# A change to a kernel

A Trainium2 kernel in raw Bass. Each change is traced through the code before it is run; then its result is given, and at the end why.

## The inputs

From the reference program:

~~~python
kernel_name = 'mk_xattn_ffn_d2_seqx_r4_6a32d1'
~~~

The reference program's inputs, by name, type and shape:

~~~text
x: float32 [2, 1024, 256]
ctx_1024: float32 [2, 154, 256]
fside_BxSxS2_0: float32 [2, 1024, 154]
mask_BxSxS2_ik0: int32 [2, 1024, 154]
L0_xattn_wq: float32 [256, 256]
L0_xattn_bq: float32 [256]
L0_xattn_wk: float32 [256, 256]
L0_xattn_bk: float32 [256]
L0_xattn_wv: float32 [256, 256]
L0_xattn_bv: float32 [256]
L0_xattn_wo: float32 [256, 256]
L0_xattn_bo: float32 [256]
L0_ffn_gate_w: float32 [8, 256]
L0_ffn_wg: float32 [8, 1024, 256]
L0_ffn_wu: float32 [8, 1024, 256]
L0_ffn_wd: float32 [8, 256, 1024]
L1_xattn_Wq: float32 [256, 256]
L1_xattn_bq: float32 [256]
L1_xattn_Wk: float32 [256, 256]
L1_xattn_bk: float32 [256]
L1_xattn_Wv: float32 [256, 256]
L1_xattn_bv: float32 [256]
L1_xattn_beta_risk: float32 []
L1_xattn_beta_prio: float32 []
L1_xattn_beta_impl: float32 []
L1_ffn_Wg: float32 [8, 256]
L1_ffn_W1: float32 [8, 256, 1024]
L1_ffn_W2: float32 [8, 512, 256]
~~~

## The kernel

This version passes the check below. Parts that the changes do not touch are left out, as marked.

~~~python
from contextlib import ExitStack
import concourse.bass as bass
from concourse import mybir
ALU = mybir.AluOpType
ACT = mybir.ActivationFunctionType
AX = mybir.AxisListType.X
F32, F16, BF16 = mybir.dt.float32, mybir.dt.float16, mybir.dt.bfloat16
I32, U32 = mybir.dt.int32, mybir.dt.uint32
P = 128
D = 256
KC = D // P
H = 16
DK = D // H
B = 2
E = 8
TOP = 2
N = 2048
NT = N // P
GT = 4
NG = NT // GT
GW = GT * P
SK = 154
KM = P
KR = SK - KM
QW = 32
VW = 2 * DK + 1
PENALTY = -1e30
BLK = 256
REGION = N + BLK
MAXBLK = N * TOP // BLK + E
AHEAD = MAXBLK + 2
TB_ROW, TB_PAD = 16, 48
TB_PACKED = 64
PACK = 32
CH = 1024
STAGES = 3
FAR = 1 << 20
EPS = 1e-5
class Chain:
    def __init__(self, eng, sem):
        self.eng, self.sem, self.n = eng, sem, 0
    def __call__(self, ins):
        self.n += 1
        ins.then_inc(self.sem, 1)
    def settle(self):
        self.eng.wait_ge(self.sem, self.n)
def two_layers(nc, a, out):
    with ExitStack() as ctx:
        def sb(name, shape, dt=F32):
            return ctx.enter_context(nc.sbuf_tensor(name, shape, dt))
        sems = {}
        def S(name):
            if name not in sems:
                sems[name] = ctx.enter_context(nc.semaphore(name))
            return sems[name]
        ps = ctx.enter_context(nc.psum_tensor("ps", [P, 8, 512], F32))
        psh = ps[:, :, :].bitcast(F16)
        psb = ps[:, :, :].bitcast(BF16)
        rows = nc.dram_tensor("rows", (E * REGION, 2 * D), F16, kind="Internal").ap()
        results = nc.dram_tensor("results", (MAXBLK * BLK, D), F32, kind="Internal").ap()
        WS = 6144
        probs = sb("probs", [P, 2 * 20 * GW], F16)
        keys = sb("keys", [P, B * 2 * H * SK], F16)
        expo = sb("expo", [P, 2 * 4 * GW], F16)
        queries = sb("queries", [P, 2 * KC * GW], F16)
        inbox = sb("inbox", [P, 2 * 2 * 1664], F16)
        heads = sb("heads", [P, 2 * 2048], F16)
        def part(arena, at, shape, dt=F32, rows=P):
            size = 1
            for n in shape[1:]:
                size *= n
            width = size * (1 if dt in (F16, BF16) else 2)
            v = arena[0:rows, at:at + width]
            if dt != F16:
                v = v.bitcast(dt)
            if len(shape) > 2:
                names = "abcdef"[:len(shape) - 1]
                v = v.rearrange("p (" + " ".join(names) + ") -> p " + " ".join(names), **dict(zip(names[1:], shape[2:])))
            return v, at + width
# ... lines 80 to 95 left out
        le = sb("le", [P, 8, 8])
        x = sb("x", [P, NT, D])
        ctxT, at = part(probs, 0, [P, B, KC, SK])
        ctxR, at = part(probs, at, [P, B, KC, 4, QW])
        w_sb = {n: sb("w_" + n, [P, KC, D]) for n in ("wq", "wo", "Wq")}
        for n in ("wk", "wv", "Wk", "Wv"):
            w_sb[n], at = part(probs, at, [P, KC, D])
        v_tmp, at = part(probs, at, [P, D])
        v_hl, at = part(probs, at, [P, 2, D], F16)
        k_parts = [part(probs, at, [P, KC, 2, SK], F16)[0], part(heads, 0, [P, KC, 2, SK], F16)[0]]
        bcol = {n: sb("b_" + n, [P, KC]) for n in ("bq", "bk", "Bq", "Bk")}
        brow = {n: sb("b_" + n, [P, D]) for n in ("bv", "bo", "Bv")}
        gate = [sb("gate0", [P, KC, E]), sb("gate1", [P, KC, E])]
        betas = sb("betas", [P, 4])
        phi, keys_at = part(keys, 0, [P, NT, SK])
        mask_raw, at = part(inbox, 0, [P, GT, SK], I32)
        maskT_raw, at = part(inbox, at, [P, GW], I32)
        maskR_raw, at = part(inbox, at, [QW, GW], I32, rows=QW)
        pen = sb("pen", [P, NT, SK], BF16)
        penT = sb("penT", [P, NG, GW], BF16)
        penR = sb("penR", [QW, NG, GW], BF16)
        k_blk, _ = part(keys, 0, [P, B, 2, H, SK], F16)
        k_rem = sb("k_rem", [P, B, 2, H, QW], F16)
        v_ext = sb("v_ext", [P, B, H, VW], F16)
        v_rem = sb("v_rem", [P, B, 4, 4, VW], F16)
        k1T = sb("k1T", [P, B, KC, SK])
        v1m = sb("v1m", [P, B, D])
        v1r = sb("v1r", [QW, B, D])
        stats = sb("stats", [P, GT, 6])
        mv = {c: sb("mv_" + c, [P, GT, 2]) for c in ("a0", "r0", "a1", "r1")}
        ve = sb("ve", [P, GT])
        ry = {c: sb("ry_" + c, [P, GT]) for c in ("a0", "r0", "a1", "r1")}
        rt = sb("rt", [P, GT])
        xln = sb("xln", [P, GT, D])
        xlr = sb("xlr", [P, GT, D])
        xT = sb("xT", [P, KC, GW])
        xTr = sb("xTr", [P, KC, GW])
# ... lines 133 to 137 left out
        e_ring, _ = part(expo, 0, [P, 4, GW])
        p_hi, at = part(probs, 0, [P, 20, GW], F16)
        p_lo, _ = part(probs, at, [P, 20, GW], F16)
        o_lo, at = part(heads, 0, [P, 2, 8, DK])
        o_sum, at = part(heads, at, [P, 2, 8, DK])
        o_n, at = part(heads, at, [P, 2, D])
        rden = sb("rden", [P, 2, 8])
        oT, at = part(heads, at, [P, 2, D])
        xo, at = part(heads, at, [P, D])
        att, at = part(expo, 0, [P, GT, SK])
        pT, at = part(expo, at, [P, GW])
        pTr, at = part(expo, at, [QW, GW], rows=QW)
        mx1 = sb("mx1", [P, GT])
        den1 = sb("den1", [P, GT])
        rd1 = sb("rd1", [P, GT])
        q1T, _ = part(queries, 0, [P, KC, GW])
        passed, at = part(queries, 0, [1, AHEAD, E], rows=1)
        skipped, at = part(queries, at, [1, E], rows=1)
        row_of, at = part(queries, at, [1, AHEAD], rows=1)
        in_use, at = part(queries, at, [1, AHEAD], rows=1)
        first_block, at = part(queries, at, [1, E], rows=1)
        room, at = part(queries, at, [1, E], rows=1)
        xp = sb("xp", [P, GT, 2 * D], F16)
        lg = sb("lg", [P, GT, E])
        mx8 = sb("mx8", [P, GT, 8])
        ix8 = sb("ix8", [P, GT, 8], U32)
        dv = sb("dv", [P, GT])
        ev = sb("ev", [P, GT])
        dn = sb("dn", [P, GT])
        sel = sb("sel", [P, GT, E])
        selb = sb("selb", [P, GT, E], BF16)
        cum = sb("cum", [P, GT + 1, E])
        cumb = sb("cumb", [P, GT + 1, E], BF16)
        ohp = sb("ohp", [P, NT, TOP, E])
        posk = sb("posk", [P, GT, TOP])
        drop = sb("drop", [P, GT, TOP])
        slotf = sb("slotf", [P, NT, TOP])
        idxf = sb("idxf", [P, NT, TOP])
        oh = sb("oh", [P, NT, TOP, E])
        pos_kept = sb("pos_kept", [P, NT, TOP])
        weight = sb("weight", [P, NT, TOP])
        slot_s = sb("slot_s", [P, NT, TOP], I32)
        slot_g = sb("slot_g", [P, NT, TOP], I32)
        cnt = sb("cnt", [P, E])
        over = sb("over", [P, E, 7])
# ... lines 183 to 187 left out
        stage, _ = part(inbox, 0, [P, STAGES, CH])
# ... lines 189 to 197 left out
        yb, keys_at = part(keys, keys_at, [P, 2, D])
        gb, _ = part(heads, 0, [P, GT, TOP, D])
        class Layer:
            pass
        L = [Layer(), Layer()]
        for n, l in enumerate(L):
# ... lines 204 to 207 left out
            l.pairs = l.hc // 2
            l.cap = (N, N * TOP * 5 // 4 // E)[n]
            l.act = (ACT.Silu, ACT.Gelu)[n]
            l.gate_col = lambda kc, c, n=n: (kc * 1024 + c * P)
# ... lines 212 to 214 left out
        L[0].chunks = [(a[w], 1024 * i, 2048 * n + 1024 * i) for n, w in enumerate(("wg", "wu", "wd")) for i in range(2)]
        L[1].chunks = [(a["W1"], 0, 0), (a["W1"], 1024, 1024), (a["W2"], 0, 2048)]
        def wait_counted(eng, sem, value):
            eng.wait_ge(sem, value)
            eng.sem_inc(S("counted"), 1)
        block = ctx.enter_context(nc.Block())
        @block.sync
        def _(sp):
# ... lines 223 to 238 left out
            for g in range(NG):
# ... lines 240 to 243 left out
                sp.dma_start(maskT_raw[:, :], a["maskT"][b, 0:KM, q0:q0 + GW]).then_inc(S("ld_mask"), 16)
                sp.dma_start(maskR_raw[0:KR, :], a["maskT"][b, KM:SK, q0:q0 + GW]).then_inc(S("ld_mask"), 16)
            for n in range(3):
                sp.dma_start(betas[:, n:n + 1], a["betas"][n].unsqueeze(0).broadcast_to([P, 1])).then_inc(S("ld_phi"), 16)
# ... lines 248 to 251 left out
            def fetch(l, e, n):
                src, col, _ = l.chunks[n]
                k = len(l.chunks)
                if isinstance(e, int):
                    if e * k + n >= STAGES:
                        sp.wait_ge(S(f"w_ready{l.n}"), e * k + n - STAGES + 1)
                    w = src[e]
                else:
                    sp.wait_ge(S(f"w_ready{l.n}"), e * k + n - STAGES + 1)
                    w = src[bass.ds(e, 1), :, :].rearrange("e p n -> (e p) n")
                sp.dma_start(stage[:, n % STAGES, :], w[:, col:col + CH]).then_inc(S(f"staged{l.n}_{n}"), 16)
            def clear_padding(l):
                def clear(e, signal):
                    row = sp.value_load(table[l.n][0:1, bass.ds(e + TB_PAD, 1)], min_val=0, max_val=E * REGION - BLK)
                    sp.dma_start(rows[bass.ds(row, BLK), :].rearrange("(p s) d -> p (s d)", p=P),
                                 zeros[:, :].bitcast(F16)).then_inc(S(signal), 16)
                sp.wait_ge(S(l.r + "_table"), 1)
                clear(0, l.r + "_padded_first")
                with sp.Fori(1, E) as e:
                    clear(e, l.r + "_padded")
# ... lines 272 to 288 left out
            with sp.Fori(2, E) as e:
                for n in range(len(L[1].chunks)):
                    fetch(L[1], e, n)
            for t in range(NT):
                sp.wait_ge(S("r1_x"), t + 1)
                sp.dma_start(out[t * P:(t + 1) * P, :], x[:, t, :]).then_inc(S("stored"), 16)
            sp.wait_ge(S("stored"), 16 * NT)
        @block.gpsimd
        def _(pool):
# ... lines 298 to 312 left out
            ch.settle()
            ch(pool.tensor_scalar(thr[:, :], iota8[:, 1:8], float(BLK), None, ALU.mult))
            pool.memset(penR[:, :, :], PENALTY).then_inc(S("consts"), 1)
            ch(pool.memset(ctxR[:, :, :, :, :], 0.0))
# ... lines 317 to 321 left out
            for g in range(NG):
                pool.wait_ge(S("ld_mask"), 48 * (g + 1))
                if g == 0:
                    pool.wait_ge(S("consts"), 1)
                pool.tensor_scalar(pen[:, g * GT:(g + 1) * GT, :], mask_raw[:, :, :], 0.0, PENALTY, ALU.is_equal, ALU.mult).then_inc(S("mask_used"), 1)
                pool.tensor_scalar(penT[:, g, :], maskT_raw[:, :], 0.0, PENALTY, ALU.is_equal, ALU.mult).then_inc(S("mask_used"), 1)
                pool.tensor_scalar(penR[0:KR, g, :], maskR_raw[0:KR, :], 0.0, PENALTY, ALU.is_equal, ALU.mult).then_inc(S("mask_used"), 1)
            def low_parts(l, e, slot, chunks):
                k = len(l.chunks)
                for n in chunks:
                    at = l.chunks[n][2]
                    pool.wait_ge(S(f"w_hi{l.n}"), e * k + n + 1)
                    pool.tensor_tensor(w_hl[slot][:, 1, at:at + CH], stage[:, n % STAGES, :], w_hl[slot][:, 0, at:at + CH],
                                       ALU.subtract).then_inc(S(f"w_ready{l.n}"), 1)
            def rest_of_experts(l):
                low_parts(l, 1, 1, range(len(l.chunks)))
                with pool.Fori(1, E // 2) as pr:
                    for slot in range(2):
                        low_parts(l, pr * 2 + slot, slot, range(len(l.chunks)))
            def scatter(l, g):
                r = l.r
                pool.wait_ge(S(r + "_xp"), g + 1)
                pool.wait_ge(S(r + "_slot"), g + 1)
                for t in range(GT):
                    for k in range(TOP):
                        pool.indirect_dma_start(
                            out=rows, out_offset=bass.IndirectOffsetOnAxis(ap=slot_s[:, g * GT + t, k:k + 1], axis=0),
                            in_=xp[:, t, :], in_offset=None, bounds_check=E * REGION - 1,
                            oob_is_err=False).then_inc(S(r + "_scattered"), 16)
            def results_stored(l):
                r = l.r
                total = pool.value_load(table[l.n][0:1, 8:9], min_val=1, max_val=MAXBLK)
                wait_counted(pool, S(r + "_stored"), total * 16 + 16)
                if l.n == 0:
                    pool.wait_ge(S("results_zero"), 16 * (MAXBLK * BLK // (P * 8)))
            def gather(l, g):
                r = l.r
                for t in range(g * GT, (g + 1) * GT):
                    if t >= GT:
                        pool.wait_ge(S(r + "_x"), t - GT + 1)
                    for k in range(TOP):
                        pool.indirect_dma_start(
                            out=gb[:, t % GT, k, :], out_offset=None, in_=results,
                            in_offset=bass.IndirectOffsetOnAxis(ap=slot_g[:, t, k:k + 1], axis=0),
                            bounds_check=MAXBLK * BLK - 1, oob_is_err=False).then_inc(S(f"{r}_gathered{t % GT}"), 16)
            def normalise(c, g, dst, roots):
                pool.wait_ge(S(c + "_root"), roots)
                for t in range(GT):
                    ins = pool.tensor_scalar(dst[:, t, :], x[:, g * GT + t, :], mv[c][:, t, 0:1], ry[c][:, t:t + 1], ALU.subtract, ALU.mult)
                    if t < GT - 1:
                        ch(ins)
                ins.then_inc(S(c + "_ln"), 1)
            def split_rows(g):
                pool.wait_ge(S("r0_ln"), g + 1)
                if g:
                    pool.wait_ge(S("r0_scattered"), 16 * GT * TOP * g)
                ch(pool.tensor_copy(xp[:, :, 0:D], xlr[:, :, :]))
                ch.settle()
                pool.tensor_tensor(xp[:, :, D:2 * D], xlr[:, :, :], xp[:, :, 0:D], ALU.subtract).then_inc(S("r0_xp"), 1)
            k0 = len(L[0].chunks)
            for g in range(NG):
                if g:
                    if g >= 2:
                        pool.wait_ge(S("r0_xT_ps"), g - 1)
                        pool.wait_ge(S("r0_xp"), g - 1)
                    normalise("r0", g - 1, xlr, g)
                if g + 1 < NG:
                    pool.wait_ge(S("a0_xT_ps"), g + 1)
                    normalise("a0", g + 1, xln, g + 2)
                if g:
                    split_rows(g - 1)
                if 1 <= g <= 2:
                    low_parts(L[0], 0, 0, range((g - 1) * STAGES, g * STAGES))
                if g:
# ... lines 396 to 401 left out
            ch.settle()
            ch(pool.tensor_tensor(betas[:, 3:4], betas[:, 3:4], betas[:, 2:3], ALU.subtract))
            ch.settle()
            pool.tensor_scalar(phi[:, :, :], phi[:, :, :], betas[:, 3:4], None, ALU.mult).then_inc(S("phi_set"), 1)
            results_stored(L[0])
            gather(L[0], 0)
# ... lines 408 to 419 left out
        def _(pe):
            def mm(o, l, r, start, stop, **kw):
                return pe.matmul(o, l, r, start=start, stop=stop, **kw)
            pe.wait_ge(S("ld_kv"), 13 * 16)
            pe.wait_ge(S("ctx_rep"), 1)
            for bank, wn in ((0, "wk"), (2, "Wk")):
                for b in range(B):
                    for oc in range(KC):
                        for kc in range(KC):
                            last = mm(ps[:, bank + b, oc * SK:(oc + 1) * SK], w_sb[wn][:, kc, oc * P:(oc + 1) * P], ctxT[:, b, kc, :], kc == 0, kc == 1)
                last.then_inc(S("kv_ps"), 1)
            for bank, wn in ((4, "wv"), (6, "Wv")):
                for b in range(B):
                    for kc in range(KC):
                        mm(ps[:, bank, b * D:(b + 1) * D], ctxT[:, b, kc, 0:KM], w_sb[wn][:, kc, :], kc == 0, kc == 1)
                    for kc in range(KC):
                        rest, rows_of = (ctxR[:, b, kc, :, :].rearrange("p a j -> p (a j)"), P) if bank == 4 else (ctxT[:, b, kc, KM:SK], KR)
                        last = mm(ps[0:rows_of, bank + 1, b * D:(b + 1) * D], rest, w_sb[wn][:, kc, :], kc == 0, kc == 1)
                last.then_inc(S("kv_ps"), 1)
            pe.wait_ge(S("ld_w"), 5 * 16)
            def turn(c, g, src, bank=0):
                pe.wait_ge(S(c + "_ln"), g + 1)
                for kc in range(KC):
                    for t in range(GT):
                        last = pe.transpose(ps[:, bank + kc, t * P:(t + 1) * P], src[:, t, kc * P:(kc + 1) * P], ident[:, :])
                last.then_inc(S(c + "_xT_ps"), 1)
            def project_q(c, g, w):
                pe.wait_ge(S(c + "_xT"), g + 1)
                for oc in range(KC):
                    for kc in range(KC):
                        last = mm(ps[:, 2 + oc, :], w[:, kc, oc * P:(oc + 1) * P], xT[:, kc, :], kc == 0, kc == 1)
                last.then_inc(S(c + "_q_ps"), 1)
            def score_max(g):
# ... lines 453 to 456 left out
                for n in range(12):
                    t, h0 = n // 3, (n % 3) * 6
                    if n == 4 and g >= 2:
                        route_positions(L[0], g - 2)
                    if n == 1:
                        pe.wait_ge(S("a0_qlo"), 2 * (g + 1))
# ... lines 463 to 474 left out
            def turn_max(g):
                pe.wait_ge(S("a0_nm"), g + 1)
                for t in range(GT):
                    last = pe.transpose(psb[0:32, 0, t * P:(t + 1) * P], nm[:, t, :], identb[:, :])
                last.then_inc(S("a0_mT_ps"), 1)
            def scores(g):
# ... lines 481 to 484 left out
                for u in range(20):
# ... lines 486 to 507 left out
                    mm(o, lp, rp, False, False)
                    mm(o, who, nmT[:, :], False, True).then_inc(S("a0_st"), 1)
            def weigh_values(g, t):
                b, at = g // 2, 6 - 2 * (t % 2)
# ... lines 512 to 527 left out
            def turn_out(g, t):
                n = 4 * g + t
                pe.wait_ge(S("a0_on"), n + 1)
                if t == 0:
                    pe.wait_ge(S("a0_mx"), 12 * min(g + 2, NG))
                if n >= 2:
                    pe.wait_ge(S("a0_oT"), n - 1)
                for kc in range(KC):
                    last = pe.transpose(ps[:, t % 2, kc * P:(kc + 1) * P], o_n[:, t % 2, kc * P:(kc + 1) * P], ident[:, :])
                last.then_inc(S("a0_oT_ps"), 1)
            def project_out(g, t):
                n = 4 * g + t
                pe.wait_ge(S("a0_oT"), n + 1)
                if n >= 2:
                    pe.wait_ge(S("a0_x"), n - 1)
                for kc in range(KC):
                    last = mm(ps[:, 2 + t % 2, 0:D], oT[:, t % 2, kc * P:(kc + 1) * P], w_sb["wo"][:, kc, :], kc == 0, kc == 1)
                last.then_inc(S("a0_op_ps"), 1)
            def route_logits(l, g):
                pe.wait_ge(S(l.r + "_xT"), g + 1)
                for t in range(GT):
                    for kc in range(KC):
                        last = mm(ps[:, l.bank, t * E:(t + 1) * E], xTr[:, kc, t * P:(t + 1) * P], gate[l.n][:, kc, :], kc == 0, kc == 1)
                last.then_inc(S(l.r + "_lg_ps"), 1)
            def route_positions(l, g):
                pe.wait_ge(S(l.r + "_sel"), g + 1)
                o = ps[:, l.bank + 1, 0:GT * E]
                mm(o, earlier[:, :], selb[:, :, :].rearrange("p t e -> p (t e)"), True, False)
                mm(o, onesb[:, :], cumb[:, 0:GT, :].rearrange("p t e -> p (t e)"), False, True).then_inc(S(l.r + "_pos_ps"), 1)
            def route_counts(l):
                pe.wait_ge(S(l.r + "_slot"), NG)
                mm(ps[:, l.bank + 1, 0:E], onesb[:, :], cumb[:, GT, :], True, True).then_inc(S(l.r + "_cnt_ps"), 1)
# ... lines 560 to 565 left out
            for g in range(NG):
# ... lines 567 to 574 left out
                for t in range(GT + 2):
# ... lines 576 to 579 left out
                    if t >= 2:
                        project_out(g, t - 2)
            pe.wait_ge(S("a0_x"), NT)
            turn("r0", NG - 1, xlr)
            route_logits(L[0], NG - 1)
            route_positions(L[0], NG - 1)
            route_counts(L[0])
            def experts(l):
                r, tb, pairs = l.r, table[l.n], l.pairs
                def turn_block(g):
                    pe.wait_ge(S(r + "_xraw"), g * 16 + 16)
                    for hf in range(2):
                        for part in range(4):
                            last = pe.transpose(psh[:, 6, part * BLK + hf * P:part * BLK + (hf + 1) * P],
                                                x_raw[:, hf, part * P:(part + 1) * P], identh[:, :])
                    last.then_inc(S(r + "_xbT_ps"), 1)
                def one_block(g, wh, wl, width):
                    pe.wait_ge(S(r + "_xbT"), g + 1)
                    for j in range(pairs):
                        pe.wait_ge(S(r + "_h32"), g * pairs + j + 1)
                        for which, col in enumerate((l.gate_col, l.up_col)):
                            for i in range(2):
                                o = ps[:, 2 * (j % 2) + which, i * BLK:i * BLK + width]
                                for kc in range(KC):
                                    at = col(kc, 2 * j + i)
                                    mm(o, wh[:, at:at + P], xbT[:, 0, kc, 0:width], kc == 0, False)
                                    mm(o, wh[:, at:at + P], xbT[:, 1, kc, 0:width], False, False)
                                    last = mm(o, wl[:, at:at + P], xbT[:, 0, kc, 0:width], False, kc == 1)
                            last.then_inc(S(r + "_gu_ps"), 1)
                    turn_block(g + 1)
                    pe.wait_ge(S(r + "_y"), g + 1)
                    for c in range(l.hc):
                        if c % 2 == 0:
                            pe.wait_ge(S(r + "_h"), g * pairs + c // 2 + 2)
                        at = l.down_at + c * D
                        for hf in range(width // P):
                            o, tk = ps[:, 4 + hf, 0:D], slice(hf * P, (hf + 1) * P)
                            mm(o, h_hi[:, c, tk], wh[:, at:at + D], c == 0, False)
                            mm(o, h_hi[:, c, tk], wl[:, at:at + D], False, False)
                            last = mm(o, h_lo[:, c, tk], wh[:, at:at + D], False, c == l.hc - 1)
                    last.then_inc(S(r + "_down"), 1)
                pe.sem_inc(S(r + "_xbT_ps"), 1)
# ... lines 622 to 636 left out
            turn("a1", 0, xln, 6)
            project_q("a1", 0, w_sb["Wq"])
            for g in range(NG):
                b = g // 2
                pe.wait_ge(S("a1_q"), g + 1)
                for t in range(GT):
                    for kc in range(KC):
                        last = mm(ps[:, 4 + t // 2, (t % 2) * SK:(t % 2 + 1) * SK], q1T[:, kc, t * P:(t + 1) * P], k1T[:, b, kc, :], kc == 0, kc == 1)
                last.then_inc(S("a1_s_ps"), 1)
                if g:
                    turn("r1", g - 1, xlr)
                    route_logits(L[1], g - 1)
                pe.wait_ge(S("a1_p"), GT * (g + 1))
                for t in range(GT):
                    pe.transpose(ps[:, 6, t * P:(t + 1) * P], att[:, t, 0:KM], ident[:, :])
                for t in range(GT):
                    last = pe.transpose(ps[0:KR, 7, t * P:(t + 1) * P], att[:, t, KM:SK], ident[:, :])
                last.then_inc(S("a1_pT_ps"), 1)
                pe.wait_ge(S("a1_pT"), 2 * (g + 1))
                for t in range(GT):
                    o = ps[:, t // 2, (t % 2) * D:(t % 2 + 1) * D]
                    mm(o, pT[:, t * P:(t + 1) * P], v1m[:, b, :], True, False)
                    last = mm(o, pTr[0:KR, t * P:(t + 1) * P], v1r[0:KR, b, :], False, True)
                last.then_inc(S("a1_o_ps"), 1)
                if g + 1 < NG:
                    turn("a1", g + 1, xln, 6)
                    if g:
                        pe.wait_ge(S("r1_lg"), g)
                    if g >= 2:
                        pe.wait_ge(S("r1_slot"), g - 1)
                    project_q("a1", g + 1, w_sb["Wq"])
                if g:
                    pe.wait_ge(S("a1_q"), min(g + 2, NG))
                    route_positions(L[1], g - 1)
            pe.wait_ge(S("r1_slot"), NG - 1)
            turn("r1", NG - 1, xlr)
            route_logits(L[1], NG - 1)
            route_positions(L[1], NG - 1)
            route_counts(L[1])
            experts(L[1])
        @block.scalar
        def _(act):
            def x_evac(c, g, dst, bank=0):
                act.wait_ge(S(c + "_xT_ps"), g + 1)
                act.copy(dst[:, :, :], ps[:, bank:bank + 2, :]).then_inc(S(c + "_xT"), 1)
            def q_parts(g):
                act.wait_ge(S("a0_q_ps"), g + 1)
                for oc in range(KC):
                    act.activation(q_hi[:, oc, :], ps[:, 2 + oc, :], ACT.Identity, bias=bcol["bq"][:, oc:oc + 1]).then_inc(S("a0_qhi"), 1)
            def gates(l, g):
                act.wait_ge(S(l.r + "_d"), g + 1)
                act.activation(ev[:, :], dv[:, :], ACT.Exp).then_inc(S(l.r + "_e"), 1)
            def high_part(l, e, slot, n):
                at = l.chunks[n][2]
                act.wait_ge(S(f"staged{l.n}_{n}"), (e + 1) * 16)
                act.copy(w_hl[slot][:, 0, at:at + CH], stage[:, n % STAGES, :]).then_inc(S(f"w_hi{l.n}"), 1)
# ... lines 693 to 734 left out
            def experts(l):
# ... lines 736 to 740 left out
                def load(g):
                    row = act.value_load(tb[0:1, bass.ds(g + TB_ROW, 1)], min_val=0, max_val=E * REGION - BLK)
                    act.dma_start(x_raw[:, :, :], rows[bass.ds(row, BLK), :].rearrange("(h p) d -> p h d", p=P)).then_inc(S(r + "_xraw"), 16)
                def one_block(g, coming=None):
                    def split(step):
                        if coming:
                            for n in l.beside[step]:
                                high_part(l, *coming, n)
                    for j in range(pairs):
                        act.wait_ge(S(r + "_h32"), g * pairs + j + 1)
                        act.wait_ge(S(r + "_gu_ps"), (g * pairs + j) * 2 + 1)
                        act.activation(s_act[:, j % 2, :], ps[:, 2 * (j % 2), :], l.act).then_inc(S(r + "_s"), 1)
                        split(j)
                    act.wait_ge(S(r + "_xbT_ps"), g + 3)
                    load(g + 2)
                    act.wait_ge(S(r + "_down"), g + 2)
                    act.wait_ge(S(r + "_stored"), g * 16 + 16)
                    act.copy(yb[:, :, :], ps[:, 4:6, 0:D]).then_inc(S(r + "_y"), 1)
                    act.wait_ge(S(r + "_y"), g + 2)
                    act.dma_start(results[bass.ds(g * BLK, BLK), :].rearrange("(h p) d -> p h d", p=P), yb[:, :, :]).then_inc(S(r + "_stored"), 16)
                    split(pairs)
                def blocks_of(e, coming=None):
                    first = act.value_load(tb[0:1, bass.ds(e, 1)], min_val=0, max_val=MAXBLK - 1)
                    end = act.value_load(tb[0:1, bass.ds(e + 1, 1)], min_val=1, max_val=MAXBLK)
                    if coming:
                        one_block(first, coming)
                        with act.If(end - first - 1):
                            with act.Fori(first + 1, end) as g:
                                one_block(g)
                    else:
                        with act.Fori(first, end) as g:
                            one_block(g)
                act.wait_ge(S(r + "_padded_first"), 16)
                act.wait_ge(S(r + "_scattered"), 16 * NT * TOP)
                load(0)
                act.wait_ge(S(r + "_padded"), 16 * (E - 1))
                act.wait_ge(S(r + "_xbT_ps"), 2)
                load(1)
                with act.Fori(0, E // 2 - 1) as pr:
                    blocks_of(pr * 2, (pr * 2 + 1, 1))
                    blocks_of(pr * 2 + 1, (pr * 2 + 2, 0))
                blocks_of(E - 2, (E - 1, 1))
                blocks_of(E - 1)
                total = act.value_load(tb[0:1, 8:9], min_val=1, max_val=MAXBLK)
                wait_counted(act, S(r + "_xraw"), total * 16 + 32)
                wait_counted(act, S(r + "_stored"), total * 16 + 16)
            act.wait_ge(S("results_zero"), 16 * (MAXBLK * BLK // (P * 8)))
            experts(L[0])
            for n in range(len(L[1].chunks)):
                high_part(L[1], 0, 0, n)
            def queries_of(g):
                x_evac("a1", g, xT, 6)
                act.wait_ge(S("a1_q_ps"), g + 1)
                for oc in range(KC):
                    last = act.activation(q1T[:, oc, :], ps[:, 2 + oc, :], ACT.Identity, bias=bcol["Bq"][:, oc:oc + 1])
                last.then_inc(S("a1_q"), 1)
            queries_of(0)
            for g in range(NG):
# ... lines 799 to 814 left out
        def _(dve):
            ch = Chain(dve, S("dve_step"))
            def row_stats(c, g):
                for t in range(GT):
                    ch(dve.bn_stats(stats[:, t, :], x[:, g * GT + t, :]))
                ch.settle()
                for t in range(GT):
                    ch(dve.bn_aggr(mv[c][:, t, :], stats[:, t, :]))
                ch.settle()
            def inverse_root(c):
                y = ry[c][:, :]
                ch(dve.tensor_scalar(ve[:, :], mv[c][:, :, 1], EPS, None, ALU.add))
                ch.settle()
                ch(dve.tensor_scalar(y.bitcast(I32), ve[:, :].bitcast(I32), -0.5, 1597463007.0, ALU.mult, ALU.add))
# ... lines 829 to 839 left out
            def layernorm(c, g, dst, roots):
                row_stats(c, g)
                inverse_root(c)
                dve.wait_ge(S(c + "_root"), roots + 1)
                for t in range(GT):
                    ins = dve.tensor_scalar(dst[:, t, :], x[:, g * GT + t, :], mv[c][:, t, 0:1], ry[c][:, t:t + 1], ALU.subtract, ALU.mult)
                    if t < GT - 1:
                        ch(ins)
                ins.then_inc(S(c + "_ln"), 1)
            dve.wait_ge(S("consts"), 1)
            ch(dve.tensor_tensor(le[:, :, :], iota8[:, :].unsqueeze(1).broadcast_to([P, 8, 8]),
# ... lines 851 to 868 left out
            def key_parts(b):
                for oc in range(KC):
                    kp, bk, kt = ps[:, b, oc * SK:(oc + 1) * SK], bcol["bk"][:, oc:oc + 1], k_parts[b]
                    ch(dve.tensor_scalar(kt[:, oc, 0, :], kp, bk, None, ALU.add))
                    ch.settle()
                    ch(dve.scalar_tensor_tensor(kt[:, oc, 1, :], kp, bk, kt[:, oc, 0, :], ALU.add, ALU.subtract))
                ch.settle()
            def key_blocks(b, oc, i):
                hs = slice(8 * oc, 8 * oc + 8)
                ch(dve.tensor_tensor(k_blk[:, b, i, hs, :], k_parts[b][:, oc, i, :].unsqueeze(1).broadcast_to([P, 8, SK]),
                                     head_of[:, :].unsqueeze(2).broadcast_to([P, 8, SK]), ALU.mult))
                ch.settle()
                last = dve.tensor_copy(k_rem[:, b, i, hs, 0:KR], k_blk[:, b, i, hs, KM:SK])
                if (oc, i) == (KC - 1, 1):
                    last.then_inc(S("keys_set"), 1)
                else:
                    ch(last)
            dve.wait_ge(S("kv_ps"), 1)
# ... lines 887 to 890 left out
            for b in range(B):
                for oc in range(KC):
                    ins = dve.tensor_scalar(k1T[:, b, oc, :], ps[:, 2 + b, oc * SK:(oc + 1) * SK], bcol["Bk"][:, oc:oc + 1], None, ALU.add)
                    if (b, oc) != (B - 1, KC - 1):
                        ch(ins)
# ... lines 896 to 900 left out
            for b in range(B):
                for rem in range(2):
# ... lines 903 to 906 left out
                    ch.settle()
                    ch(dve.tensor_tensor(v_hl[:, 1, :], v_tmp[:, :], v_hl[:, 0, :], ALU.subtract))
                    ch.settle()
                    for i, at in ((0, 0), (1, DK + 1)):
# ... lines 911 to 925 left out
            def q_low(g):
                for oc in range(KC):
                    dve.wait_ge(S("a0_qhi"), 2 * g + oc + 1)
                    dve.scalar_tensor_tensor(q_lo[:, oc, :], ps[:, 2 + oc, :], bcol["bq"][:, oc:oc + 1], q_hi[:, oc, :],
                                             ALU.add, ALU.subtract).then_inc(S("a0_qlo"), 1)
            def maxima(g):
                for n in range(12):
                    t, h0, at = n // 3, (n % 3) * 6, 2 * (n % 2)
                    if n == 7 and g >= 2:
                        place(L[0], g - 2)
                    dve.wait_ge(S("a0_s_ps"), 12 * g + n + 1)
                    if n % 3 < 2:
                        v = ps[:, at:at + 2, 0:3 * SK].rearrange("p b (h s) -> p b h s", s=SK)
                        dve.tensor_reduce(mx[:, t, h0:h0 + 6].rearrange("p (b h) -> p b h", b=2), v, AX, ALU.max).then_inc(S("a0_mx"), 1)
                    else:
                        ch(dve.tensor_reduce(mx[:, t, h0:h0 + 3], ps[:, at, 0:3 * SK].rearrange("p (h s) -> p h s", s=SK), AX, ALU.max))
                        dve.tensor_reduce(mx[:, t, h0 + 3:h0 + 4], ps[:, at + 1, 0:SK].unsqueeze(1), AX, ALU.max).then_inc(S("a0_mx"), 1)
                dve.wait_ge(S("a0_mx"), 12 * (g + 1))
                ch(dve.tensor_scalar(nm[:, :, 0:H], mx[:, :, :], -1.0, None, ALU.mult))
                ch.settle()
                dve.scalar_tensor_tensor(nm[:, :, H:2 * H], mx[:, :, :], -1.0, nm[:, :, 0:H], ALU.mult, ALU.subtract).then_inc(S("a0_nm"), 1)
            def rows_to_send(l, g):
                if g:
                    dve.wait_ge(S(l.r + "_scattered"), 16 * GT * TOP * g)
                dve.wait_ge(S(l.r + "_ln"), g + 1)
                o = xp[:, :, :]
                ch(dve.tensor_copy(o[:, :, 0:D], xlr[:, :, :]))
                ch.settle()
                dve.tensor_tensor(o[:, :, D:2 * D], xlr[:, :, :], o[:, :, 0:D], ALU.subtract).then_inc(S(l.r + "_xp"), 1)
            def choose(l, g):
                r = l.r
                tg = slice(g * GT, (g + 1) * GT)
                dve.wait_ge(S(r + "_lg_ps"), g + 1)
                dve.tensor_copy(lg[:, :, :].rearrange("p t e -> p (t e)"), ps[:, l.bank, 0:GT * E]).then_inc(S(r + "_lg"), 1)
                dve.wait_ge(S(r + "_lg"), g + 1)
                for t in range(GT):
                    ch(dve.max(mx8[:, t, :], lg[:, t, :]))
                ch.settle()
                for t in range(GT):
                    ch(dve.max_index(ix8[:, t, :], mx8[:, t, :], lg[:, t, :]))
                dve.tensor_tensor(dv[:, :], mx8[:, :, 1], mx8[:, :, 0], ALU.subtract).then_inc(S(r + "_d"), 1)
                ch.settle()
                ch(dve.tensor_copy(idxf[:, tg, :], ix8[:, :, 0:TOP]))
                ch.settle()
                for t in range(g * GT, (g + 1) * GT):
                    ch(dve.tensor_tensor(oh[:, t, :, :], iota8[:, :].unsqueeze(1).broadcast_to([P, TOP, E]),
                                         idxf[:, t, :].unsqueeze(2).broadcast_to([P, TOP, E]), ALU.is_equal))
                ch.settle()
                ch(dve.tensor_tensor(sel[:, :, :], oh[:, tg, 0, :], oh[:, tg, 1, :], ALU.add))
                if g == 0:
                    ch(dve.memset(cum[:, 0, :], 0.0))
                else:
                    ch(dve.tensor_copy(cum[:, 0, :], cum[:, GT, :]))
                ch.settle()
                ch(dve.tensor_copy(selb[:, :, :], sel[:, :, :]))
                for t in range(GT):
                    ch(dve.tensor_tensor(cum[:, t + 1, :], cum[:, t, :], sel[:, t, :], ALU.add))
                    ch.settle()
                dve.tensor_copy(cumb[:, :, :], cum[:, :, :]).then_inc(S(r + "_sel"), 1)
            def place(l, g):
                r = l.r
                tg = slice(g * GT, (g + 1) * GT)
                dve.wait_ge(S(r + "_pos_ps"), g + 1)
                pos = ps[:, l.bank + 1, 0:GT * E].rearrange("p (t e) -> p t e", e=E)
                for k in range(TOP):
                    ch(dve.tensor_tensor(ohp[:, tg, k, :], oh[:, tg, k, :], pos, ALU.mult))
                ch.settle()
                ch(dve.tensor_reduce(posk[:, :, :], ohp[:, tg, :, :], AX, ALU.add))
                dve.wait_ge(S(r + "_e"), g + 1)
                ch(dve.tensor_scalar(dn[:, :], ev[:, :], 1.0, None, ALU.add))
                ch.settle()
                ch(dve.reciprocal(weight[:, tg, 0], dn[:, :]))
                ch(dve.tensor_scalar(drop[:, :, :], posk[:, :, :], float(l.cap), None, ALU.is_ge))
                ch(dve.tensor_scalar(pos_kept[:, tg, :], posk[:, :, :], float(l.cap - 1), None, ALU.min))
                ch(dve.scalar_tensor_tensor(slotf[:, tg, :], idxf[:, tg, :], float(REGION), posk[:, :, :], ALU.mult, ALU.add))
                ch.settle()
                ch(dve.tensor_tensor(weight[:, tg, 1], weight[:, tg, 0], ev[:, :], ALU.mult))
                ch.settle()
                ch(dve.tensor_scalar(posk[:, :, :], drop[:, :, :], -1.0, 1.0, ALU.mult, ALU.add))
                ch.settle()
                ch(dve.tensor_tensor(weight[:, tg, :], weight[:, tg, :], posk[:, :, :], ALU.mult))
                dve.scalar_tensor_tensor(slot_s[:, tg, :], drop[:, :, :], float(FAR), slotf[:, tg, :], ALU.mult, ALU.add).then_inc(S(r + "_slot"), 1)
            def count(l):
                r, tb = l.r, table[l.n]
                ch(dve.memset(tb[:, :], 0))
                dve.wait_ge(S(r + "_cnt_ps"), 1)
                ch(dve.tensor_scalar(cnt[:, :], ps[:, l.bank + 1, 0:E], float(l.cap), None, ALU.min))
                ch.settle()
                ch(dve.tensor_tensor(over[:, :, :], cnt[:, :].unsqueeze(2).broadcast_to([P, E, 7]),
                                     thr[:, :].unsqueeze(1).broadcast_to([P, E, 7]), ALU.is_gt))
                ch.settle()
                ch(dve.tensor_reduce(nblk[:, :], over[:, :, :], AX, ALU.add))
                ch.settle()
                ch(dve.tensor_scalar(nblk[:, :], nblk[:, :], 1.0, None, ALU.add))
                ch.settle()
                ch(dve.tensor_tensor(lem[:, :, :], le[:, :, :], nblk[:, :].unsqueeze(1).broadcast_to([P, E, E]), ALU.mult))
                ch.settle()
                ch(dve.tensor_reduce(blk_end[:, :], lem[:, :, :], AX, ALU.add))
                ch.settle()
                be = blk_end[0:1, :]
                ch(dve.tensor_copy(tb[0:1, 1:9], be))
                ch(dve.tensor_tensor(passed[:, :, :], iota[0:1, :].unsqueeze(2).broadcast_to([1, AHEAD, E]),
                                     be.unsqueeze(1).broadcast_to([1, AHEAD, E]), ALU.is_ge))
                ch(dve.tensor_scalar(skipped[:, :], nblk[0:1, :], float(-BLK), float(REGION), ALU.mult, ALU.add))
                ch(dve.tensor_tensor(first_block[:, :], be, nblk[0:1, :], ALU.subtract))
                ch(dve.scalar_tensor_tensor(room[:, :], nblk[0:1, :], float(BLK), cnt[0:1, :], ALU.mult, ALU.subtract))
                ch(dve.tensor_scalar(in_use[:, :], iota[0:1, :], blk_end[0:1, 7:8], None, ALU.is_lt))
                ch(dve.scalar_tensor_tensor(tb[0:1, TB_PAD:TB_PAD + E], iota8[0:1, :], float(REGION), cnt[0:1, :], ALU.mult, ALU.add))
                ch.settle()
                ch(dve.tensor_tensor(passed[:, :, :], passed[:, :, :], skipped[:, :].unsqueeze(1).broadcast_to([1, AHEAD, E]), ALU.mult))
                ch.settle()
                ch(dve.tensor_scalar(room[:, :], room[:, :], float(P), None, ALU.is_ge))
                ch(dve.scalar_tensor_tensor(first_block[:, :], first_block[:, :], float(PACK), be, ALU.mult, ALU.add))
                ch(dve.tensor_reduce(row_of[:, :], passed[:, :, :], AX, ALU.add))
                ch.settle()
                ch(dve.scalar_tensor_tensor(row_of[:, :], iota[0:1, :], float(BLK), row_of[:, :], ALU.mult, ALU.add))
                ch.settle()
                ch(dve.scalar_tensor_tensor(tb[0:1, TB_PACKED:TB_PACKED + E], first_block[:, :], 2.0, room[:, :], ALU.mult, ALU.add))
                dve.tensor_tensor(tb[0:1, TB_ROW:TB_ROW + AHEAD], row_of[:, :], in_use[:, :], ALU.mult).then_inc(S(r + "_table"), 1)
                ch(dve.tensor_tensor(blk_row[:, :], blk_end[:, :], nblk[:, :], ALU.subtract))
                ch.settle()
                for k in range(TOP):
                    ch(dve.tensor_tensor(ohp[:, :, k, :], oh[:, :, k, :], blk_row[:, :].unsqueeze(1).broadcast_to([P, NT, E]), ALU.mult))
                ch.settle()
                ch(dve.tensor_reduce(slotf[:, :, :], ohp[:, :, :, :], AX, ALU.add))
                ch.settle()
                dve.scalar_tensor_tensor(slot_g[:, :, :], slotf[:, :, :], float(BLK), pos_kept[:, :, :], ALU.mult, ALU.add).then_inc(S(r + "_slotg"), 1)
            q_low(0)
            maxima(0)
            for g in range(NG):
# ... lines 1056 to 1058 left out
                for u in range(20):
                    dve.wait_ge(S("a0_phi"), 20 * g + u + 1)
                    dve.tensor_tensor(p_lo[:, u, :], e_ring[:, u % 4, :], p_hi[:, u, :], ALU.subtract).then_inc(S("a0_plo"), 1)
                    if g + 1 < NG and u == 4:
                        dve.wait_ge(S(f"ld_x{g + 1}"), 16)
# ... lines 1064 to 1071 left out
                if g + 1 < NG:
                    q_low(g + 1)
                    maxima(g + 1)
                else:
                    place(L[0], g - 1)
                for t in range(GT + 2):
                    if t < GT:
# ... lines 1079 to 1102 left out
            dve.wait_ge(S("r0_xp"), NG - 1)
            layernorm("r0", NG - 1, xlr, NG - 1)
            choose(L[0], NG - 1)
            place(L[0], NG - 1)
            count(L[0])
            def experts(l):
# ... lines 1109 to 1113 left out
                def turned(g):
                    dve.wait_ge(S(r + "_xbT_ps"), g + 2)
                    dve.tensor_copy(xbT[:, :, :, :].rearrange("p a b c -> p (a b c)"), psh[:, 6, :]).then_inc(S(r + "_xbT"), 1)
                turned(0)
                with dve.Fori(0, total) as g:
                    dve.wait_ge(S(r + "_down"), g + 1)
                    for j in range(pairs):
# ... lines 1121 to 1129 left out
                        dve.wait_ge(S(r + "_hh"), n + 1)
                        dve.tensor_tensor(hl, h32[:, j % 2, :], hh, ALU.subtract).then_inc(S(r + "_h"), 1)
                    turned(g + 1)
            def combine(l, t):
                r = l.r
                dve.wait_ge(S(f"{r}_gathered{t % GT}"), 32 * (t // GT + 1))
                ch(dve.scalar_tensor_tensor(x[:, t, :], gb[:, t % GT, 0, :], weight[:, t, 0:1], x[:, t, :], ALU.mult, ALU.add))
                ch.settle()
                dve.scalar_tensor_tensor(x[:, t, :], gb[:, t % GT, 1, :], weight[:, t, 1:2], x[:, t, :], ALU.mult, ALU.add).then_inc(S(r + "_x"), 1)
            experts(L[0])
            def combine_group(g):
                for t in range(g * GT, (g + 1) * GT):
                    combine(L[0], t)
                dve.wait_ge(S("r0_x"), GT * (g + 1))
                layernorm("a1", g, xln, g)
            combine_group(0)
            dve.wait_ge(S("phi_set"), 1)
            for g in range(NG):
                dve.wait_ge(S("a1_s_ps"), g + 1)
                for j in range(2):
                    ch(dve.scalar_tensor_tensor(att[:, 2 * j:2 * j + 2, :], ps[:, 4 + j, 0:2 * SK].rearrange("p (t s) -> p t s", s=SK), float(D) ** -0.5,
                                                phi[:, g * GT + 2 * j:g * GT + 2 * j + 2, :], ALU.mult, ALU.add))
                ch.settle()
                ch(dve.tensor_reduce(mx1[:, :], att[:, :, :], AX, ALU.max))
                ch.settle()
                dve.tensor_scalar(mx1[:, :], mx1[:, :], -1.0, None, ALU.mult).then_inc(S("a1_nm"), 1)
                if g:
                    rows_to_send(L[1], g - 1)
                if g + 1 < NG:
                    combine_group(g + 1)
                if g:
                    choose(L[1], g - 1)
                dve.wait_ge(S("a1_p"), GT * (g + 1))
                ch(dve.reciprocal(rd1[:, :], den1[:, :]))
                ch.settle()
                dve.wait_ge(S("a1_o_ps"), g + 1)
                for t in range(GT):
                    n = g * GT + t
                    dve.scalar_tensor_tensor(x[:, n, :], ps[:, t // 2, (t % 2) * D:(t % 2 + 1) * D], rd1[:, t:t + 1], x[:, n, :],
                                             ALU.mult, ALU.add).then_inc(S("a1_x"), 1)
                dve.wait_ge(S("a1_x"), GT * (g + 1))
                if g:
                    dve.wait_ge(S("r1_xT_ps"), g)
                layernorm("r1", g, xlr, g)
                if g:
                    place(L[1], g - 1)
            rows_to_send(L[1], NG - 1)
            choose(L[1], NG - 1)
            place(L[1], NG - 1)
            count(L[1])
            experts(L[1])
            for t in range(NT):
                combine(L[1], t)
def kernel(**inputs):
    import numpy as np
    import concourse.bacc as bacc
    from concourse.bass_utils import run_bass_kernel_spmd
    i = {k: np.asarray(v) for k, v in inputs.items()}
    def by_row_chunk(w):
        e, r, c = w.shape
        return w.reshape(e, r // P, P, c).transpose(0, 2, 1, 3).reshape(e, P, -1)
    def column(b):
        return b.reshape(KC, P).T
    laid = {
        "x": i["x"].reshape(N, D),
        "ctxT": i["ctx_1024"].transpose(0, 2, 1),
        "mask": i["mask_BxSxS2_ik0"].reshape(N, SK),
        "maskT": i["mask_BxSxS2_ik0"].transpose(0, 2, 1),
        "phi": i["fside_BxSxS2_0"].reshape(N, SK),
        "wq": i["L0_xattn_wq"], "wk": i["L0_xattn_wk"], "wv": i["L0_xattn_wv"], "wo": i["L0_xattn_wo"],
        "bq": column(i["L0_xattn_bq"]), "bk": column(i["L0_xattn_bk"]), "bv": i["L0_xattn_bv"], "bo": i["L0_xattn_bo"],
# ... lines 1201 to 1209 left out
    }
    nc = bacc.Bacc("TRN2", target_bir_lowering=False, num_devices=1)
    arrays, a = {}, {}
    for name, v in laid.items():
        v = np.ascontiguousarray(v)
        arrays["in_" + name] = v
        a[name] = nc.dram_tensor("in_" + name, v.shape, mybir.dt.from_np(v.dtype), kind="ExternalInput").ap()
    out = nc.dram_tensor("out_x", (N, D), F32, kind="ExternalOutput").ap()
# ... lines 1218 to 1221 left out
~~~

## The check

Each version is built for the chip and then run in the instruction-level simulator with its race detector on. The run must end, and the outputs must be finite and agree with the reference within bounds. A version can fail by a data race, a semaphore race, a deadlock, NaN or inf, wrong values, a read of memory that it has not written, or a refusal by the build. The simulator fills memory that was never written with NaN and refuses most reads of bytes that still belong to an earlier tile.

## Change 1, to the kernel above

~~~diff
--- before.py
+++ after.py
@@ -111,7 +111,8 @@
         mask_raw, at = part(inbox, 0, [P, GT, SK], I32)
         maskT_raw, at = part(inbox, at, [P, GW], I32)
         maskR_raw, at = part(inbox, at, [QW, GW], I32, rows=QW)
-        pen = sb("pen", [P, NT, SK], BF16)
+        penalties = sb("penalties", [P, NT * SK], F16)
+        pen, _ = part(penalties, 0, [P, NT, SK], BF16)
         penT = sb("penT", [P, NG, GW], BF16)
         penR = sb("penR", [QW, NG, GW], BF16)
         k_blk, _ = part(keys, 0, [P, B, 2, H, SK], F16)
@@ -158,6 +159,7 @@
         first_block, at = part(queries, at, [1, E], rows=1)
         room, at = part(queries, at, [1, E], rows=1)
         xp = sb("xp", [P, GT, 2 * D], F16)
+        xps = [xp, part(penalties, 0, [P, GT, 2 * D], F16)[0]]
         lg = sb("lg", [P, GT, E])
         mx8 = sb("mx8", [P, GT, 8])
         ix8 = sb("ix8", [P, GT, 8], U32)
@@ -346,7 +348,7 @@
                     for k in range(TOP):
                         pool.indirect_dma_start(
                             out=rows, out_offset=bass.IndirectOffsetOnAxis(ap=slot_s[:, g * GT + t, k:k + 1], axis=0),
-                            in_=xp[:, t, :], in_offset=None, bounds_check=E * REGION - 1,
+                            in_=xps[g % 2 if l.n else 0][:, t, :], in_offset=None, bounds_check=E * REGION - 1,
                             oob_is_err=False).then_inc(S(r + "_scattered"), 16)
             def results_stored(l):
                 r = l.r
@@ -652,6 +654,8 @@
                 for t in range(GT):
                     last = pe.transpose(ps[0:KR, 7, t * P:(t + 1) * P], att[:, t, KM:SK], ident[:, :])
                 last.then_inc(S("a1_pT_ps"), 1)
+                if g == NG - 1:
+                    route_positions(L[1], g - 1)
                 pe.wait_ge(S("a1_pT"), 2 * (g + 1))
                 for t in range(GT):
                     o = ps[:, t // 2, (t % 2) * D:(t % 2 + 1) * D]
@@ -665,8 +669,8 @@
                     if g >= 2:
                         pe.wait_ge(S("r1_slot"), g - 1)
                     project_q("a1", g + 1, w_sb["Wq"])
-                if g:
-                    pe.wait_ge(S("a1_q"), min(g + 2, NG))
+                if 1 <= g < NG - 1:
+                    pe.wait_ge(S("a1_q"), g + 2)
                     route_positions(L[1], g - 1)
             pe.wait_ge(S("r1_slot"), NG - 1)
             turn("r1", NG - 1, xlr)
@@ -944,14 +948,14 @@
                 ch(dve.tensor_scalar(nm[:, :, 0:H], mx[:, :, :], -1.0, None, ALU.mult))
                 ch.settle()
                 dve.scalar_tensor_tensor(nm[:, :, H:2 * H], mx[:, :, :], -1.0, nm[:, :, 0:H], ALU.mult, ALU.subtract).then_inc(S("a0_nm"), 1)
-            def rows_to_send(l, g):
-                if g:
-                    dve.wait_ge(S(l.r + "_scattered"), 16 * GT * TOP * g)
-                dve.wait_ge(S(l.r + "_ln"), g + 1)
-                o = xp[:, :, :]
+            def rows_to_send(g):
+                if g >= 2:
+                    dve.wait_ge(S("r1_scattered"), 16 * GT * TOP * (g - 1))
+                dve.wait_ge(S("r1_ln"), g + 1)
+                o = xps[g % 2]
                 ch(dve.tensor_copy(o[:, :, 0:D], xlr[:, :, :]))
                 ch.settle()
-                dve.tensor_tensor(o[:, :, D:2 * D], xlr[:, :, :], o[:, :, 0:D], ALU.subtract).then_inc(S(l.r + "_xp"), 1)
+                dve.tensor_tensor(o[:, :, D:2 * D], xlr[:, :, :], o[:, :, 0:D], ALU.subtract).then_inc(S("r1_xp"), 1)
             def choose(l, g):
                 r = l.r
                 tg = slice(g * GT, (g + 1) * GT)
@@ -1153,12 +1157,12 @@
                 ch(dve.tensor_reduce(mx1[:, :], att[:, :, :], AX, ALU.max))
                 ch.settle()
                 dve.tensor_scalar(mx1[:, :], mx1[:, :], -1.0, None, ALU.mult).then_inc(S("a1_nm"), 1)
-                if g:
-                    rows_to_send(L[1], g - 1)
                 if g + 1 < NG:
                     combine_group(g + 1)
                 if g:
                     choose(L[1], g - 1)
+                if g == NG - 1:
+                    place(L[1], g - 1)
                 dve.wait_ge(S("a1_p"), GT * (g + 1))
                 ch(dve.reciprocal(rd1[:, :], den1[:, :]))
                 ch.settle()
@@ -1171,9 +1175,9 @@
                 if g:
                     dve.wait_ge(S("r1_xT_ps"), g)
                 layernorm("r1", g, xlr, g)
-                if g:
+                rows_to_send(g)
+                if 1 <= g < NG - 1:
                     place(L[1], g - 1)
-            rows_to_send(L[1], NG - 1)
             choose(L[1], NG - 1)
             place(L[1], NG - 1)
             count(L[1])
~~~

### Trace

1. The hunks in diff order:
   - `pen` becomes a BF16 view of the new F16 tensor `penalties`.
   - `xps = [xp, part(penalties, 0, [P, GT, 2 * D], F16)[0]]` makes a second send buffer.
   - `scatter` reads `xps[g % 2 if l.n else 0]`.
   - On PE, `route_positions(L[1], 2)` moves ahead of the `a1_pT` wait at g=3. The later call covers only g=1 and g=2, with `a1_q` wait g+2.
   - `rows_to_send(g)` serves layer 1 only and waits `r1_scattered` for 128*(g-1) from g=2 on.
   - On DVE, the send moves to just after `layernorm("r1", g, ...)`. `place(L[1], 2)` at g=3 moves to just after `choose`, and the tail send goes.

2. Space and views. `penalties` holds 16*154 = 2464 two-byte elements per partition, the same as the old `pen`. The second buffer takes 4*512 = 2048 of them and starts at 0, so it fits. `part` bitcasts for BF16 and leaves F16 alone. The DVE copy and subtract write SBUF, and the indirect DMA reads SBUF as before. No new byte is needed.

3. Is `pen` still live when `xps[1]` is first written? That write is `rows_to_send(1)` in layer 1. The pool writes `pen` in its mask loop in layer 0. The exact PE read sits in partly omitted code (`score_max`), but the score maxima are announced through `a0_s_ps`, which DVE `maxima` waits for through 12*4 before layer 0 finishes. Layer 1 sends come much later on DVE. Nothing in the printed layer 1 code reads `pen`. Every half of the buffer is written (`0:D`, then `D:2*D`) before `r1_xp` rises, so the scatter reads no unwritten bytes.

4. Does the earlier send keep `xlr` intact? `layernorm("r1", g, xlr, g)` writes it and increments `r1_ln`. `rows_to_send(g)` waits for g+1 and then reads it on DVE. Its final subtract is announced on `r1_xp`, not on the `ch` chain. The next `xlr` overwrite waits `r1_xT_ps` and follows a whole iteration of DVE work with settles. PE's turn only reads `xlr`, so the two readers do not conflict. The first copy is settled before the subtract reads it.

5. Could the moved PE call deadlock? At g=3, PE has run `route_logits(L[1], 2)`, then the `att` transposes, then waits `r1_sel` for 3. DVE reaches `choose(L[1], 2)` after incrementing `a1_nm`, with no wait on `a1_pT` or `a1_o_ps` before it. `choose` needs `r1_lg_ps`=3, which PE has already issued. So `r1_sel` reaches 3, PE gives `r1_pos_ps`=3, and `place` proceeds once `r1_e`=3. The ACT loop that gives `r1_e` is left out (lines 799 to 814). No cycle follows from the printed waits.

6. Is the dropped `a1_q` wait at g=3 needed? PE waited `a1_q` for g+1 = 4 at the start of that iteration, and the old value was min(5,4)=4. The same condition is already met. `l.bank` is left out, so the bank cannot be named from the print. The last reader of the position bank is `place(1)`, at the end of DVE iteration 2, settled before `choose(2)` raises `r1_sel` to 3. The overwrite by group 2 is therefore ordered after it. `selb` and `cumb` are next rewritten by `choose(3)` at the tail, after `place(2)` has waited `r1_pos_ps`=3. `ev` and `dv` are likewise released, since `place(2)` waits `r1_e` and reads `ev` before the tail `choose`.

7. Now the buffer reuse wait, `S("r1_scattered"), 16 * GT * TOP * (g - 1)`. Each group issues 8 DMAs of 16, which is 128.
   - g=0: no wait, and `xp` is written. Layer 0's use of `xp` ended before its experts could load.
   - g=1: no wait, and `xps[1]` is written for the first time.
   - g=2: wait 128. At that moment DVE has run only `place(0)` (end of iteration 1), because `place(1)` follows the send in iteration 2. So `r1_slot` is 1, only `scatter(0)` can have been issued, and the largest possible count is 128. The wait is exact.

8. g=3: the wait is 256, meant to say that groups 0 and 1 have left their buffers, since `xps[1]` held group 1. What can have been issued by then? `place(1)` ended iteration 2, so `r1_slot`=2. In iteration 3 the moved `if g == NG - 1: place(L[1], g - 1)` raises `r1_slot` to 3 before this send. `r1_xp` is already 3, because `rows_to_send(2)` ran at the end of iteration 2. Both waits in `scatter(L[1], 2)` are therefore satisfied, and the pool can issue 8 more DMAs on the same semaphore. The possible total is 384 while DVE waits for 256.

9. Does anything hold `scatter(2)` until group 1 has landed? `scatter` waits only for `_xp` and `_slot`. Before the change, `rows_to_send(2)` waited 256 before raising `r1_xp` to 3, so group 2 could not start before group 1 had finished. Now that send waits 128 only. Between `place(2)` and the g=3 send, DVE waits `a1_p`, `a1_o_ps`, `a1_x`, `r1_xT_ps` and `r1_root`, none of which depends on group 1's scatter in the printed lines. The pool's layer 1 sequence (lines 408 to 419) is left out. An unseen wait there could restore the order.

10. Does issue order on the pool queue help? The Trainium skill's page "DMA: Bandwidth & Descriptors" says that DMAs finish on up to 16 engines independently. When two in flight share one semaphore, the later one's early increments can fill the count before the earlier has landed. So 256 can be reached by, for example, 250 increments from groups 0 and 1 and 6 from group 2. The wait does not identify the DMAs that read `xps[1]`, and the copy `xps[1][:, :, 0:D]` may overwrite rows still being scattered.

11. The remaining consumers. ACT waits `r1_scattered` for 16*NT*TOP = 512, the full total, so that wait is exact. Scatter 3 reads `xps[1]` after `r1_xp`=4. `slot_s` is written per group and not reused within the layer. These hold.

12. Weighing. The send at g=3 waits for 256 on a semaphore that group 2's DMAs may also be raising, a concurrency created by the early `place(L[1], 2)` together with the relaxed wait at g=2. In time, group 1 will usually have landed, so the values may well be right. The ordering is still not proven by the wait. The underlying overwrite of `xps[1]` is the matching data hazard, but the ambiguous semaphore is met first. The forecast is a semaphore race on `r1_scattered`.

Verdict before the run: it fails with a semaphore race (chance of passing: 9 in 100).

### Result

The version failed with a semaphore race.

~~~text
SemaphoreRace: DVE (I-8197) waits for semaphore $155 r1_scattered >= 256, which can be met by Pool (I-775) (incremented it to 144), Pool (I-778) (incremented it to 160), Pool (I-781) (incremented it to 176), Pool (I-784) (incremented it to 192), Pool (I-787) (incremented it to 208), Pool (I-790) (incremented it to 224), Pool (I-793) (incremented it to 240), Pool (I-796) (incremented it to 256) and also by Pool (I-801) (incremented it to 272), Pool (I-804) (incremented it to 288), Pool (I-807) (incremented it to 304), Pool (I-810) (incremented it to 320), Pool (I-813) (incremented it to 336), Pool (I-816) (incremented it to 352), Pool (I-819) (incremented it to 368), Pool (I-822) (incremented it to 384): on hardware the wait may pass after either.
~~~

## Trying a fix

Steps 8 to 10 found this fault: I-775 to I-796, up to 256, are scatter group 1, and I-801 to I-822, 272 to 384, are group 2, released by the early `place(L[1], 2)`. The repair tried here counts 256 before that `place` raises `r1_slot` to 3.

~~~diff
--- before.py
+++ after.py
@@ -1163,4 +1163,5 @@
                     choose(L[1], g - 1)
                 if g == NG - 1:
+                    dve.wait_ge(S("r1_scattered"), 16 * GT * TOP * (g - 1))
                     place(L[1], g - 1)
                 dve.wait_ge(S("a1_p"), GT * (g + 1))
~~~

At the new wait `r1_slot` is 2, so 256 is the most that can arrive. Group 2 then follows the counted increments, which also makes the retained wait in `rows_to_send(3)` safe. Groups 0 and 1 need only sends and placements already made, and the kernel before the change waited for 256 earlier in this iteration, so a deadlock is unlikely. A hazard in left-out lines, hidden by the first error, is the remaining risk. Chance of passing: 87 in 100.

The patched version passed the check.

The run confirms in the simulator, not on a chip, that no second fault was hidden, and that no left-out Pool line holds group 1's scatter behind `place(L[1], 2)`, as the forecast presumed. The patch cures the fault, with more order than the buffers need: `place(L[1], 2)` and `scatter(L[1], 2)` now follow group 1's scatter, so the two scatters lose their overlap. The wait at g=2 needs no mending.

## Why change 1 failed

The deciding rule is the one that step 10 takes from the Trainium skill's page "DMA: Bandwidth & Descriptors": early engine increments of a later DMA can fill the count for an unfinished earlier one. Before the change, `rows_to_send(2)` waited for 256 before raising `r1_xp` to 3, so group 2 could not start earlier. A chip could overwrite rows still being read; the failing run reports only the semaphore race, and shows no wrong values.

The trace in hindsight. The forecast was right. Steps 8 and 9 decided it: `r1_slot` and `r1_xp` both at 3 let `scatter(2)` go.

Step 6 leaves open which bank `l.bank` gives. If the position bank is 2 or 3, its claim about the last reader still holds: PE waits for `a1_q` to reach 4 at g=2 before it issues `route_positions(L[1], 1)`, so the reads in `queries_of(3)` come before `place(1)`.

Steps 5 and 9 left the hidden ACT and Pool lines open. The failing run shows that no hidden Pool wait separates groups 1 and 2. The overwrite of `xps[1]` in step 12 is closed in the patched version by the wait for 256 ahead of `place(L[1], 2)`, which precedes the g=3 send on DVE.

To carry over. When a second send buffer relaxes a wait so that two groups of DMAs can be in flight, check whether they share a semaphore: a count meant for the older group can be filled by the newer, so where a wait takes less than the full total, either each buffer needs its own semaphore or the newer group must be released only after the older count is reached.
